# A change to a kernel

A Trainium2 kernel in Tile for eight cores. Each change is traced through the code before it is run; then its result is given, and at the end why.

## The inputs

From the reference program:

~~~python
kernel_name = 'mk_prb_d1_jaxref_r8_249ffe'
~~~

The reference program's inputs, by name, type and shape, before any split over the cores:

~~~text
L0_attn_u: bfloat16 [2, 2048, 128]
L0_attn_in_proj_w: bfloat16 [642, 128]
L0_attn_conv_w: bfloat16 [384, 1, 4]
L0_attn_conv_b: bfloat16 [384]
L0_attn_dt_bias: bfloat16 [2]
L0_attn_A_log: bfloat16 [2]
L0_attn_D_param: bfloat16 [2]
L0_attn_norm_w: bfloat16 [256]
L0_attn_out_proj_w: bfloat16 [128, 256]
L0_ffn_gate_w: bfloat16 [8, 128]
L0_ffn_w1: bfloat16 [8, 341, 128]
L0_ffn_w2: bfloat16 [8, 341, 128]
L0_ffn_w3: bfloat16 [8, 128, 341]
~~~

## The kernel

This version passes the check below.

~~~python
import contextlib
import numpy as np
import concourse.bass as bass
from concourse import mybir
BF = mybir.dt.bfloat16
F32 = mybir.dt.float32
ACT = mybir.ActivationFunctionType
ALU = mybir.AluOpType
ALL = ("core_a", "core_b", "hbm")
GROUPS = [list(range(8))]
M3 = (113, 113, 115)
BUFS = {"m": 2, "h1": 2, "h2": 2, "acc0": 1, "acc1": 1}
def input_shard_spec():
    return {
        "L0_ffn_w1": (ALL, None, None),
        "L0_ffn_w2": (ALL, None, None),
        "L0_ffn_w3": (ALL, None, None),
    }
def core_table():
    t = np.zeros((8, 128, 8), np.float32)
    for r in range(8):
        j = r % 4
        t[r, :, 0] = 1.0 if j > 0 else 0.0
        t[r, :, 1] = 1.0 if j > 0 else 0.0
        t[r, :, 2] = 1.0 if j > 1 else 0.0
        t[r, :, 3] = 1.0 if j > 2 else 0.0
        t[r, :, 4] = 1.0 - t[r, :, 2]
        t[r, :, 5] = 1.0 - t[r, :, 3]
    return t
def kernel(tc, ins, outs):
    nc = tc.nc
    pe, dve, act, pool, sp = nc.tensor, nc.vector, nc.scalar, nc.gpsimd, nc.sync
    u = ins["L0_attn_u"].rearrange("b l d -> (b l) d")
    ins = {k: (v[tuple(slice(None) for _ in v.shape)]) for k, v in ins.items()}
    win = ins["L0_attn_in_proj_w"]
    pid = nc.partition_id()
    table = nc.inline_tensor(core_table(), name="core_table")
    AP = bass.AP
    with (
        tc.sbuf_pool(name="sb", bufs=1) as sb,
        tc.sbuf_pool(name="rot", bufs=3) as rot,
        tc.psum_pool(name="ps", bufs=1) as ps,
        contextlib.ExitStack() as stack,
    ):
        walls = [sb.tile([128, 8, 2 * m + 128], BF, name=f"wall{j}") for j, m in enumerate(M3)]
        sall = sb.tile([128, 8, 130], BF, name="sall")
        bigs = [sb.tile([128, 8, 256], BF, name=f"big{h}") for h in range(2)]
        cc = stack.enter_context(tc.collective(replica_groups=GROUPS, shared_outs=[t[:] for t in (*walls, sall, *bigs)], sems=6))
        ET = mybir.EngineType
        stack.enter_context(tc.manual_schedule(engines={ET.Activation, ET.Pool, ET.PE, ET.DVE}))
        incs = []
        def send(k, dst, src):
            incs.append(cc.remote_dma_broadcast_einops(dst[:], src, remote_sem=cc.sems[k], repeat="R p f -> S p R f"))
        def arrived(k, dst):
            cc.wait_inc(cc.sems[k], incs[k], acquire=[dst[:]])
        def bank(name, tag="m"):
            return ps.tile([128, 512], F32, name=name, tag=tag, bufs=BUFS[tag])
        def bankb(name, tag="m"):
            return ps.tile([128, 1024], BF, name=name, tag=tag, bufs=BUFS[tag])
        def bcast_row(ap1d, n):
            return ap1d.unsqueeze(0).broadcast_to([128, n])
        alog = sb.tile([128, 2], BF, name="alog")
        act.dma_start(out=alog[:], in_=bcast_row(ins["L0_attn_A_log"], 2))
        wx = sb.tile([128, 3, 128], BF, name="wx")
        act.dma_start(out=wx[:], in_=win[256:640, :].rearrange("(p j) c -> p j c", j=3))
        cw = sb.tile([128, 3, 4], BF, name="cw")
        act.dma_start(out=cw[:], in_=ins["L0_attn_conv_w"].rearrange("(p j) o k -> p j (o k)", j=3))
        us = sb.tile([128, 5, 128], BF, name="us")
        pool.memset(us[:, 4, :], 0.0)
        onesb = sb.tile([128, 512], BF, name="onesb")
        dve.memset(onesb[:], 1.0)
        sp.dma_start(out=us[:, 0:4, :].rearrange("p (h j) c -> p h (j c)", h=2), in_=u[bass.ds(pid * 512, 512), :].rearrange("(h p j) c -> p h (j c)", h=2, j=2))
        sp.dma_start(out=us[0:3, 4, :], in_=u[bass.ds(((pid + 7) % 8) * 512 + 509, 3), :])
        tab = sb.tile([128, 8], F32, name="tab")
        sp.dma_start(out=tab[:], in_=table[bass.ds(pid, 1), :, :].rearrange("o p k -> p (o k)"))
        dg = sb.tile([10, 128], BF, name="dg")
        pool.dma_start(out=dg[0:2, :], in_=win[640:642, :])
        pool.dma_start(out=dg[2:10, :], in_=ins["L0_ffn_gate_w"][:, :])
        wz = sb.tile([128, 2, 128], BF, name="wz")
        w1n = sb.tile([115, 3, 128], BF, name="w1n")
        w2n = sb.tile([115, 3, 128], BF, name="w2n")
        w3n = sb.tile([128, 341], BF, name="w3n")
        for dst, src in ((w1n, ins["L0_ffn_w1"]), (w2n, ins["L0_ffn_w2"])):
            win3 = AP(tensor=src.tensor, offset=src.offset, ap=[[128, 115], [113 * 128, 3], [1, 128]])
            sp.dma_start(out=dst[:], in_=win3)
        sp.dma_start(out=w3n[:], in_=ins["L0_ffn_w3"][0, :, :])
        dtb = sb.tile([128, 2], BF, name="dtb")
        dve.memset(dtb[:], 0.0)
        sp.dma_start(out=dtb[0:1, :], in_=ins["L0_attn_dt_bias"].unsqueeze(0))
        cbr = sb.tile([128, 384], BF, name="cbr")
        dve.memset(cbr[:], 0.0)
        sp.dma_start(out=cbr[0:1, :], in_=ins["L0_attn_conv_b"].unsqueeze(0))
        sp.dma_start(out=wz[:], in_=win[0:256, :].rearrange("(p j) c -> p j c", j=2))
        dpar = sb.tile([128, 2], BF, name="dpar")
        sp.dma_start(out=dpar[:], in_=bcast_row(ins["L0_attn_D_param"], 2))
        cbc = sb.tile([128, 1], BF, name="cbc")
        for h in range(2):
            sp.dma_start(out=cbc[h * 64:(h + 1) * 64, :], in_=ins["L0_attn_conv_b"][320:384].unsqueeze(1))
        wo = sb.tile([128, 256], BF, name="wo")
        sp.dma_start(out=wo[:], in_=ins["L0_attn_out_proj_w"][:, :])
        nw = sb.tile([128, 2], BF, name="nw")
        sp.dma_start(out=nw[:], in_=ins["L0_attn_norm_w"].rearrange("(h p) -> p h", p=128))
        onesf = sb.tile([128, 128], F32, name="onesf")
        dve.memset(onesf[:], 1.0)
        epst = sb.tile([128, 1], F32, name="epst")
        dve.memset(epst[:], 1e-5)
        identb = sb.tile([128, 128], BF, name="identb")
        pool.affine_select(out=identb[:], in_=onesb[:, 0:128], pattern=[[1, 128]], compare_op=ALU.is_equal, fill=0.0, base=0, channel_multiplier=-1)
        wk = sb.tile([128, 3, 4, 128], BF, name="wk")
        def scale_taps(eng, j):
            eng.tensor_tensor(out=wk[:, j], in0=wx[:, j, :].unsqueeze(1).broadcast_to([128, 4, 128]), in1=cw[:, j, :].unsqueeze(2).broadcast_to([128, 4, 128]), op=ALU.mult)
        for j in range(3):
            scale_taps(pool, j)
        identf = sb.tile([128, 128], F32, name="identf")
        pool.affine_select(out=identf[:], in_=onesf[:], pattern=[[1, 128]], compare_op=ALU.is_equal, fill=0.0, base=0, channel_multiplier=-1)
        upf = sb.tile([128, 128], F32, name="upf")
        pool.affine_select(out=upf[:], in_=onesf[:], pattern=[[1, 128]], compare_op=ALU.is_ge, fill=0.0, base=0, channel_multiplier=-1)
        wss = [sb.tile([128, 2 * m + 128], BF, name=f"ws{j}") for j, m in enumerate(M3)]
        for j, m in enumerate(M3):
            pool.memset(wss[j][96:128, 2 * m:2 * m + 128], 0.0)
        iota = sb.tile([128, 8], F32, name="iota")
        pool.iota(iota[:], pattern=[[1, 8]], base=0, channel_multiplier=0, allow_small_or_imprecise_dtypes=True)
        def warmup(n):
            warm = bank("warm", "acc0")
            for _ in range(n):
                pe.matmul(warm[:], lhsT=onesb[:, 0:128], rhs=onesb[:], start=True, stop=True)
        warmup(7)
        aneg = sb.tile([128, 2], F32, name="aneg")
        act.activation(out=aneg[:], in_=alog[:], func=ACT.Exp)
        st6 = sb.tile([128, 5, 6], F32, name="st6")
        mv = sb.tile([128, 5, 2], F32, name="mv")
        for i in range(5):
            dve.bn_stats(st6[:, i, :], us[:, i, :])
        for i in range(5):
            dve.bn_aggr(mv[:, i, :], st6[:, i, :])
        rstd = sb.tile([128, 5], F32, name="rstd")
        act.activation(out=rstd[:], in_=mv[:, :, 1], func=ACT.Sqrt, bias=epst[:])
        ptu = bankb("ptu")
        for i in range(4):
            pe.transpose(ptu[:, i * 128:(i + 1) * 128], us[:, i, :], identb[:])
        ptd = bankb("ptd", "acc1")
        pe.transpose(ptd[:, 0:10], dg[:, :], identb[0:10, 0:10])
        dgT = sb.tile([128, 10], BF, name="dgT")
        act.copy(dgT[:], ptd[:, 0:10])
        uT = sb.tile([128, 512], BF, name="uT")
        act.copy(uT[:], ptu[:, 0:512])
        pg = bank("pg", "acc1")
        pgv = pg[:, 0:32].rearrange("p (i e) -> p i e", i=4)
        for i in range(4):
            pe.matmul(pgv[:, i, :], lhsT=uT[:, i * 128:(i + 1) * 128], rhs=dgT[:, 2:10], start=True, stop=True)
        pe.matmul(pg[:, 32:40], lhsT=onesb[:, 0:128], rhs=dgT[:, 2:10], start=True, stop=True)
        dve.tensor_scalar(out=aneg[:], in0=aneg[:], scalar1=-1.0, scalar2=None, op0=ALU.mult)
        unused = sb.tile([128, 1], F32, name="unused")
        act.activation(out=unused[:], in_=epst[:], func=ACT.Softplus)
        dve.reciprocal(out=rstd[:], in_=rstd[:])
        dve.tensor_tensor(out=rstd[:, 4:5], in0=rstd[:, 4:5], in1=tab[:, 0:1], op=ALU.mult)
        xn = sb.tile([128, 5, 128], BF, name="xn")
        for i in (4, 0, 1, 2, 3):
            dve.tensor_scalar(out=xn[:, i, :], in0=us[:, i, :], scalar1=mv[:, i, 0:1], scalar2=rstd[:, i:i + 1], op0=ALU.subtract, op1=ALU.mult)
        gs = sb.tile([128, 8], F32, name="gs")
        dve.tensor_copy(gs[:], pg[:, 32:40])
        lg = sb.tile([128, 4, 8], F32, name="lg")
        dve.tensor_tensor(out=lg[:], in0=gs[:].unsqueeze(1).broadcast_to([128, 4, 8]), in1=mv[:, 0:4, 0].unsqueeze(2).broadcast_to([128, 4, 8]), op=ALU.mult)
        dve.tensor_tensor(out=lg[:], in0=pgv, in1=lg[:], op=ALU.subtract)
        dve.tensor_tensor(out=lg[:], in0=lg[:], in1=rstd[:, 0:4].unsqueeze(2).broadcast_to([128, 4, 8]), op=ALU.mult)
        warmup(3)
        ptfs = []
        def expert_T(j):
            m = M3[j]
            pt = ps.tile([128, 384], BF, name=f"ptf{j}", tag="h2" if j else "m", bufs=2)
            pe.transpose(pt[:, 0:m], w1n[0:m, j, :], identb[0:m, 0:m])
            pe.transpose(pt[:, 128:128 + m], w2n[0:m, j, :], identb[0:m, 0:m])
            pe.transpose(pt[0:m, 256:384], w3n[:, j * 113:j * 113 + m], identb[:])
            src = pt[:, 0:256].rearrange("p (a b) -> p a b", a=2)[:, :, 0:m]
            act.copy(wss[j][:, 0:2 * m].rearrange("p (a b) -> p a b", a=2), src)
            act.copy(wss[j][0:m, 2 * m:2 * m + 128], pt[0:m, 256:384])
            send(j, walls[j], wss[j][:])
        expert_T(0)
        warmup(2)
        wT = sb.tile([128, 4, 384], BF, name="wT")
        for hf in range(2):
            pt = bankb("ptw", "h1")
            for kk in range(2):
                for j in range(3):
                    o = kk * 384 + j * 128
                    pe.transpose(pt[:, o:o + 128], wk[:, j, hf * 2 + kk, :], identb[:])
            o = wT[:, hf * 2:hf * 2 + 2, :].rearrange("c k (p j) -> c k j p", j=3)
            i = pt[:, 0:768].rearrange("c (k j p) -> c k j p", k=2, j=3)
            if hf:
                dve.tensor_copy(o, i)
            else:
                act.copy(o, i)
        ptx = bankb("ptx", "acc0")
        pe.transpose(ptx[:, 512:516], xn[0:4, 4, :], identb[0:4, 0:4])
        for i in range(4):
            pe.transpose(ptx[:, i * 128:(i + 1) * 128], xn[:, i, :], identb[:])
        xT = sb.tile([128, 516], BF, name="xT")
        act.copy(xT[:, 1:4], ptx[:, 512:515])
        for h in range(2):
            act.copy(xT[:, 4 + h * 256:260 + h * 256].rearrange("c (p j) -> c j p", j=2), ptx[:, h * 256:(h + 1) * 256].rearrange("c (j p) -> c j p", j=2))
        warmup(2)
        pdt = bank("pdt", "acc1")
        pdv = pdt[:, 0:8].rearrange("p (i h) -> p i h", h=2)
        pe.matmul(pdv, lhsT=onesb[:, 0:128], rhs=dtb[:].unsqueeze(1).broadcast_to([128, 4, 2]), start=True, stop=False, skip_group_check=True)
        for i in range(4):
            pe.matmul(pdv[:, i, :], lhsT=xT[:, 4 + i * 128:132 + i * 128], rhs=dgT[:, 0:2], start=False, stop=True, skip_group_check=True)
        dt = sb.tile([128, 2, 4], F32, name="dt")
        act.activation(out=dt[:], in_=pdv.rearrange("p i h -> p h i"), func=ACT.Softplus)
        dtA = sb.tile([128, 2, 4], F32, name="dtA")
        m8 = sb.tile([128, 4, 8], F32, name="m8")
        for i in range(4):
            dve.max(out=m8[:, i, :], in_=lg[:, i, :])
        ed = sb.tile([128, 4], F32, name="ed")
        dve.tensor_tensor(out=ed[:], in0=m8[:, :, 1], in1=m8[:, :, 0], op=ALU.subtract)
        dve.tensor_tensor(out=dtA[:], in0=dt[:], in1=aneg[:].unsqueeze(2).broadcast_to([128, 2, 4]), op=ALU.mult)
        pxs = {}
        def conv_xb(i):
            px = pxs[i] = bank("px", "h1" if i < 2 else "h2")
            for k in range(4):
                pe.matmul(px[:, 0:320], lhsT=xT[:, i * 128 + k + 1:i * 128 + k + 129], rhs=wT[:, k, 0:320], start=(k == 0), stop=False)
            pe.matmul(px[:, 0:320], lhsT=onesb[:, 0:128], rhs=cbr[:, 0:320], start=False, stop=True)
        ptz = bankb("ptz", "h2")
        for j in range(2):
            pe.transpose(ptz[:, j * 128:(j + 1) * 128], wz[:, j, :], identb[:])
        wzT = sb.tile([128, 256], BF, name="wzT")
        expert_T(1)
        act.copy(wzT[:].rearrange("c (p j) -> c j p", j=2), ptz[:, 0:256].rearrange("c (j p) -> c j p", j=2))
        expert_T(2)
        conv_xb(0)
        pcum = bank("pcum", "acc1")
        pe.matmul(pcum[:, 0:8], lhsT=upf[:], rhs=dtA[:].rearrange("p h i -> p (h i)"), start=True, stop=True)
        conv_xb(1)
        cum = sb.tile([128, 2, 4], F32, name="cum")
        dve.tensor_copy(cum[:], pcum[:, 0:8].rearrange("p (h i) -> p h i", h=2))
        ix = sb.tile([128, 4, 8], mybir.dt.uint32, name="ix")
        for i in range(4):
            dve.max_index(out=ix[:, i, :], in_max=m8[:, i, :], in_values=lg[:, i, :])
        ixf = sb.tile([128, 4, 2], F32, name="ixf")
        dve.tensor_copy(ixf[:], ix[:, :, 0:2])
        oh = sb.tile([128, 2, 4, 8], F32, name="oh")
        for k in range(2):
            dve.tensor_tensor(out=oh[:, k], in0=iota[:].unsqueeze(1).broadcast_to([128, 4, 8]), in1=ixf[:, :, k].unsqueeze(2).broadcast_to([128, 4, 8]), op=ALU.is_equal)
        act.activation(out=ed[:], in_=ed[:], func=ACT.Exp)
        L = sb.tile([128, 2, 4, 128], BF, name="L")
        Ld = sb.tile([128, 2, 4, 128], BF, name="Ld")
        Ec = sb.tile([128, 4, 128], F32, name="Ec")
        for h in range(2):
            pr = bank("pr")
            prv = pr[:].rearrange("p (i t) -> p i t", i=4)
            for i in range(4):
                pe.matmul(prv[:, i, :], lhsT=cum[:, h, i:i + 1].broadcast_to([128, 128]), rhs=identf[:], start=True, stop=True)
            ag = rot.tile([128, 4, 128], F32, name="ag", tag="ag", bufs=2)
            dve.tensor_tensor(out=ag[:], in0=prv, in1=cum[:, h, :].unsqueeze(2).broadcast_to([128, 4, 128]), op=ALU.subtract)
            act.activation(out=Ec[h * 64:(h + 1) * 64], in_=prv[h * 64:(h + 1) * 64], func=ACT.Exp)
            act.activation(out=L[:, h], in_=ag[:], func=ACT.Exp)
            if h == 0:
                tw = sb.tile([128, 2, 4], F32, name="tw")
                dve.tensor_scalar(out=tw[:, 1], in0=ed[:], scalar1=1.0, scalar2=None, op0=ALU.add)
                dve.reciprocal(out=tw[:, 0], in_=tw[:, 1])
                dve.tensor_tensor(out=tw[:, 1], in0=ed[:], in1=tw[:, 0], op=ALU.mult)
                for k in range(2):
                    dve.tensor_tensor(out=oh[:, k], in0=oh[:, k], in1=tw[:, k].unsqueeze(2).broadcast_to([128, 4, 8]), op=ALU.mult)
                route = sb.tile([128, 4, 8], BF, name="route")
                dve.tensor_tensor(out=route[:], in0=oh[:, 0], in1=oh[:, 1], op=ALU.add)
        conv_xb(2)
        conv_xb(3)
        c2w = sb.tile([128, 4, 2, 64], BF, name="c2w")
        for a in range(2):
            pool.tensor_copy(c2w[:, :, a, :], wT[:, :, 320:384])
        cbf = sb.tile([128, 1], F32, name="cbf")
        pool.tensor_copy(cbf[:], cbc[:])
        DI = sb.tile([128, 2, 128], BF, name="DI")
        for h in range(2):
            pool.tensor_tensor(out=DI[:, h, :], in0=identb[:], in1=dpar[:, h:h + 1].broadcast_to([128, 128]), op=ALU.mult)
        nw16 = sb.tile([128, 2], F32, name="nw16")
        pool.tensor_scalar(out=nw16[:], in0=nw[:], scalar1=16.0, scalar2=None, op0=ALU.mult)
        for h in range(2):
            pool.affine_select(out=L[:, h], in_=L[:, h], pattern=[[0, 4], [1, 128]], compare_op=ALU.is_ge, fill=0.0, base=0, channel_multiplier=-1)
            pool.tensor_tensor(out=Ld[:, h], in0=L[:, h], in1=dt[:, h, :].unsqueeze(2).broadcast_to([128, 4, 128]), op=ALU.mult)
        for k in range(3):
            arrived(k, walls[k])
        ptr = bankb("ptr")
        for i in range(4):
            pe.transpose(ptr[0:8, i * 128:(i + 1) * 128], route[:, i, :], identb[:])
        rT = sb.tile([8, 512], BF, name="rT")
        for h in range(2):
            dve.tensor_copy(rT[:, h * 256:(h + 1) * 256].rearrange("c (p j) -> c j p", j=2), ptr[0:8, h * 256:(h + 1) * 256].rearrange("c (j p) -> c j p", j=2))
        Rb = sb.tile([128, 8, 512], BF, name="Rb")
        for e in range(8):
            sp.dma_start(out=Rb[:, e, :], in_=rT[e:e + 1, :].unsqueeze(1).broadcast_to([1, 128, 512]))
        pc = bank("pc", "acc1")
        for k in range(4):
            pe.matmul(pc[:], lhsT=c2w[:, k].rearrange("p a b -> p (a b)"), rhs=xT[:, k + 1:k + 513], start=(k == 0), stop=(k == 3))
        xB = sb.tile([128, 4, 320], BF, name="xB")
        for i in range(4):
            act.activation(out=xB[:, i, :], in_=pxs[i][:, 0:320], func=ACT.Silu)
        C2 = sb.tile([128, 512], BF, name="C2")
        act.activation(out=C2[:], in_=pc[:], func=ACT.Silu, bias=cbf[:])
        sz = sb.tile([128, 2, 512], BF, name="sz")
        def gate_z(h):
            pz = bank("pz")
            pe.matmul(pz[:], lhsT=wzT[:, h * 128:(h + 1) * 128], rhs=xT[:, 4:516], start=True, stop=True)
            act.activation(out=sz[:, h, :], in_=pz[:], func=ACT.Silu)
        xrT = sb.tile([128, 8, 512], BF, name="xrT")
        units = [(hf, j, q) for hf in range(2) for j in range(3) for q in range(4)]
        accs = [None, None]
        live = {}
        def first(n):
            hf, j, q = units[n]
            m, wv = M3[j], walls[j]
            p1 = bank("p1", "h1")
            for e2 in range(2):
                pe.matmul(p1[0:m, e2 * 256:(e2 + 1) * 256], lhsT=wv[:, 2 * q + e2, 0:m], rhs=xT[:, 4 + hf * 256:260 + hf * 256], start=True, stop=True)
            s1 = rot.tile([128, 512], BF, name="s1", tag="s1", bufs=6)
            act.activation(out=s1[0:m, :], in_=p1[0:m, :], func=ACT.Silu)
            live[n] = s1
        def second(n):
            hf, j, q = units[n]
            m, wv = M3[j], walls[j]
            p2 = bank("p2", "h2")
            for e2 in range(2):
                pe.matmul(p2[0:m, e2 * 256:(e2 + 1) * 256], lhsT=wv[:, 2 * q + e2, m:2 * m], rhs=xrT[:, 2 * q + e2, hf * 256:(hf + 1) * 256], start=True, stop=True)
            a = rot.tile([128, 512], BF, name="a", tag="a", bufs=4)
            dve.tensor_tensor(out=a[0:m, :], in0=live[n][0:m, :], in1=p2[0:m, :], op=ALU.mult)
            live[n] = a
        def third(n):
            hf, j, q = units[n]
            m, wv = M3[j], walls[j]
            if accs[hf] is None:
                accs[hf] = ps.tile([128, 2, 128], F32, name="acc", tag=f"acc{hf}", bufs=1)
            av = live.pop(n)[:].rearrange("p (e t j) -> p e j t", e=2, j=2)
            for e2 in range(2):
                for jj in range(2):
                    pe.matmul(accs[hf][:, jj, :], lhsT=av[0:m, e2, jj, :], rhs=wv[0:m, 2 * q + e2, 2 * m:2 * m + 128],
                              start=(j == 0 and q == 0 and e2 == 0 and jj == 0), stop=(j == 2 and q == 3 and e2 == 1), skip_group_check=True)
        o = outs[0].rearrange("b l d -> (b l) d").rearrange("(r h p j) c -> h p r (j c)", r=8, h=2, j=2)
        def finish_half(hf):
            res = sb.tile([128, 2, 128], BF, name=f"res{hf}")
            dve.tensor_tensor(out=res[:], in0=t1[:, 2 * hf:2 * hf + 2], in1=accs[hf][:], op=ALU.add)
            send(4 + hf, bigs[hf], res[:].rearrange("p j c -> p (j c)"))
        def store_half(hf):
            arrived(4 + hf, bigs[hf])
            for q in range(2):
                sp.dma_start(out=o[hf][:, 4 * q:4 * q + 4, :], in_=bigs[hf][:, 4 * q:4 * q + 4, :])
        BT = sb.tile([64, 512], BF, name="BT")
        Bw = sb.tile([128, 4, 2, 64], BF, name="Bw")
        Mt = sb.tile([128, 2, 4, 128], BF, name="Mt")
        R = sb.tile([128, 3, 128], F32, name="R")
        pay = sb.tile([128, 130], BF, name="pay")
        pp = sb.tile([128, 4], F32, name="pp")
        R16 = sb.tile([128, 3, 128], BF, name="R16")
        CP = sb.tile([128, 512], BF, name="CP")
        pq = sb.tile([128, 4, 128], F32, name="pq")
        CE = sb.tile([128, 512], BF, name="CE")
        sel = sb.tile([128, 3, 130], BF, name="sel")
        cf = sb.tile([128, 4], F32, name="cf")
        sin = sb.tile([128, 128], F32, name="sin")
        sinb = sb.tile([128, 128], BF, name="sinb")
        yg = sb.tile([128, 2, 512], BF, name="yg")
        sq = sb.tile([128, 2, 512], BF, name="sq")
        woT = sb.tile([128, 2, 128], BF, name="woT")
        rr = sb.tile([128, 4], F32, name="rr")
        rsx = sb.tile([128, 4], F32, name="rsx")
        rsg = sb.tile([128, 4], mybir.dt.int32, name="rsg")
        rst = sb.tile([128, 4], F32, name="rst")
        t1 = sb.tile([128, 4, 128], F32, name="t1")
        held = {}
        def bt():
            ptb = bankb("ptb")
            for i in range(4):
                pe.transpose(ptb[0:64, i * 128:(i + 1) * 128], xB[:, i, 256:320], identb[:])
            act.copy(BT[:], ptb[0:64, 0:512])
        def weighted_b():
            for h in range(2):
                pool.tensor_tensor(out=Bw[:, :, h, :], in0=xB[:, :, 256:320], in1=Ld[:, h, :, 127].unsqueeze(2).broadcast_to([128, 4, 64]), op=ALU.mult)
        def decays():
            dve.memset(pp[:, 0:1], 1.0)
            dve.tensor_copy(pp[:, 1:2], Ec[:, 0, 127:128])
            for i in range(1, 3):
                dve.tensor_tensor(out=pp[:, i + 1:i + 2], in0=pp[:, i:i + 1], in1=Ec[:, i, 127:128], op=ALU.mult)
            dve.tensor_tensor(out=pay[:, 128:130].bitcast(F32), in0=pp[:, 3:4], in1=Ec[:, 3, 127:128], op=ALU.mult)
        def states():
            psS = bank("psS")
            for i in range(4):
                for h in range(2):
                    pe.matmul(psS[h * 64:(h + 1) * 64, i * 128:(i + 1) * 128], lhsT=Bw[:, i, h, :], rhs=xB[:, i, h * 128:(h + 1) * 128], start=True, stop=True)
            dve.tensor_copy(R[:, 0, :], psS[:, 0:128])
            for i in range(1, 4):
                dst = R[:, i, :] if i < 3 else pay[:, 0:128]
                dve.scalar_tensor_tensor(out=dst, in0=R[:, i - 1, :], scalar=Ec[:, i, 127:128], in1=psS[:, i * 128:(i + 1) * 128], op0=ALU.mult, op1=ALU.add)
            send(3, sall, pay[:])
            pool.tensor_copy(R16[:], R[:])
        def scaled_c():
            pool.tensor_tensor(out=CE[:], in0=C2[:], in1=Ec[:].rearrange("p i t -> p (i t)"), op=ALU.mult)
            pool.tensor_tensor(out=CP[:].rearrange("p (i t) -> p i t", i=4), in0=CE[:].rearrange("p (i t) -> p i t", i=4), in1=pp[:].unsqueeze(2).broadcast_to([128, 4, 128]), op=ALU.mult)
        def gram():
            pgm = held["pgm"] = bank("pgm")
            for i in range(4):
                pe.matmul(pgm[:, i * 128:(i + 1) * 128], lhsT=BT[:, i * 128:(i + 1) * 128], rhs=C2[0:64, i * 128:(i + 1) * 128], start=True, stop=True)
        def mix(h):
            dve.tensor_tensor(out=Mt[:, h], in0=Ld[:, h], in1=held["pgm"][:].rearrange("p (i t) -> p i t", i=4), op=ALU.mult)
            pool.tensor_tensor(out=Mt[:, h], in0=Mt[:, h], in1=DI[:, h, :].unsqueeze(1).broadcast_to([128, 4, 128]), op=ALU.add)
        def carry_in():
            arrived(3, sall)
            dve.tensor_copy(sel[:], sall[:, bass.ds((pid // 4) * 4, 3), :])
            selD = sel[:, :, 128:130].bitcast(F32)
            pool.tensor_scalar(out=cf[:, 3:4], in0=selD[:, 1, :], scalar1=tab[:, 2:3], scalar2=tab[:, 4:5], op0=ALU.mult, op1=ALU.add)
            pool.tensor_scalar(out=cf[:, 2:3], in0=selD[:, 2, :], scalar1=tab[:, 3:4], scalar2=tab[:, 5:6], op0=ALU.mult, op1=ALU.add)
            pool.tensor_scalar(out=cf[:, 1:2], in0=cf[:, 2:3], scalar1=tab[:, 2:3], scalar2=None, op0=ALU.mult)
            pool.tensor_scalar(out=cf[:, 0:1], in0=cf[:, 2:3], scalar1=cf[:, 3:4], scalar2=tab[:, 1:2], op0=ALU.mult, op1=ALU.mult)
        def carry_mix():
            dve.tensor_scalar(out=sin[:], in0=sel[:, 0, 0:128], scalar1=cf[:, 0:1], scalar2=None, op0=ALU.mult)
            dve.scalar_tensor_tensor(out=sin[:], in0=sel[:, 1, 0:128], scalar=cf[:, 1:2], in1=sin[:], op0=ALU.mult, op1=ALU.add)
            dve.scalar_tensor_tensor(out=sinb[:], in0=sel[:, 2, 0:128], scalar=tab[:, 3:4], in1=sin[:], op0=ALU.mult, op1=ALU.add)
        def local_outputs(h):
            py = held[h] = bank("py")
            hs = slice(h * 64, (h + 1) * 64)
            for i in range(4):
                pe.matmul(py[:, i * 128:(i + 1) * 128], lhsT=xB[:, i, h * 128:(h + 1) * 128], rhs=Mt[:, h, i, :], start=(i == 0), stop=False, skip_group_check=True)
            for i in range(1, 4):
                pe.matmul(py[:, i * 128:(i + 1) * 128], lhsT=R16[hs, i - 1, :], rhs=CE[hs, i * 128:(i + 1) * 128], start=False, stop=False, skip_group_check=True)
        def carried_outputs(h):
            hs = slice(h * 64, (h + 1) * 64)
            pe.matmul(held[h][:], lhsT=sinb[hs, :], rhs=CP[hs, :], start=False, stop=True, skip_group_check=True)
            dve.tensor_tensor(out=yg[:, h, :], in0=held[h][:], in1=sz[:, h, :], op=ALU.mult)
            pool.tensor_tensor(out=sq[:, h, :], in0=yg[:, h, :], in1=yg[:, h, :], op=ALU.mult)
        def out_weights():
            pto = bankb("pto")
            for h in range(2):
                pe.transpose(pto[:, h * 128:(h + 1) * 128], wo[:, h * 128:(h + 1) * 128], identb[:])
            for h in range(2):
                act.activation(out=woT[:, h, :], in_=pto[:, h * 128:(h + 1) * 128], func=ACT.Copy, scale=nw16[:, h:h + 1])
        def square_sums():
            pss = held["pss"] = bank("pss")
            sqv = sq[:].rearrange("p h (q t j) -> p h q j t", q=2, j=2)
            for i in range(4):
                for h in range(2):
                    pe.matmul(pss[:, i:i + 1], lhsT=sqv[:, h, i // 2, i % 2, :], rhs=onesb[:, 0:1], start=(h == 0), stop=(h == 1))
            dve.tensor_scalar(out=rsx[:], in0=pss[:, 0:4], scalar1=256e-5, scalar2=None, op0=ALU.add)
            dve.tensor_scalar(out=rsg[:], in0=rsx[:].bitcast(mybir.dt.int32), scalar1=1, scalar2=None, op0=ALU.logical_shift_right)
            dve.tensor_scalar(out=rr[:].bitcast(mybir.dt.int32), in0=rsg[:], scalar1=-1.0, scalar2=float(0x5F3759DF), op0=ALU.mult, op1=ALU.add)
        def newton():
            for _ in range(3):
                pool.tensor_tensor(out=rst[:], in0=rr[:], in1=rr[:], op=ALU.mult)
                pool.tensor_tensor(out=rst[:], in0=rst[:], in1=rsx[:], op=ALU.mult)
                pool.tensor_scalar(out=rst[:], in0=rst[:], scalar1=-0.5, scalar2=1.5, op0=ALU.mult, op1=ALU.add)
                pool.tensor_tensor(out=rr[:], in0=rr[:], in1=rst[:], op=ALU.mult)
        def project():
            pm = held["pm"] = bank("pm")
            ygv = yg[:].rearrange("p h (q t j) -> p h q j t", q=2, j=2)
            for i in range(4):
                for h in range(2):
                    pe.matmul(pm[:, i * 128:(i + 1) * 128], lhsT=ygv[:, h, i // 2, i % 2, :], rhs=woT[:, h, :], start=(h == 0), stop=(h == 1))
        def residual():
            for i in range(4):
                act.activation(out=pq[:, i, :], in_=held["pm"][:, i * 128:(i + 1) * 128], func=ACT.Copy, scale=rr[:, i:i + 1])
            pool.tensor_tensor(out=t1[:], in0=pq[:], in1=us[:, 0:4, :], op=ALU.add)
        def scaled(eng, *es):
            for e in es:
                eng.tensor_tensor(out=xrT[:, e, :], in0=xT[:, 4:516], in1=Rb[:, e, :], op=ALU.mult)
        weighted_b()
        gate_z(0)
        bt()
        gate_z(1)
        decays()
        scaled(dve, 0, 1)
        first(0)
        states()
        gram()
        scaled(pool, 6, 7)
        first(1)
        second(0)
        scaled(dve, 2, 3)
        out_weights()
        first(2)
        second(1)
        scaled(dve, 4, 5)
        scaled_c()
        first(3)
        mix(0)
        mix(1)
        plan = {
            3: [lambda: local_outputs(0)],
            4: [lambda: local_outputs(1)],
            5: [carry_in, carry_mix],
            7: [lambda: carried_outputs(0), lambda: carried_outputs(1)],
            9: [project],
            10: [square_sums, newton],
            14: [residual],
            17: [lambda: finish_half(0)],
            20: [lambda: store_half(0)],
        }
        AHEAD = 4
        for n in range(24):
            if n + AHEAD < 24:
                first(n + AHEAD)
            third(n)
            for f in plan.get(n, ()):
                f()
            if n + 2 < 24:
                second(n + 2)
        finish_half(1)
        store_half(1)
~~~

## The check

Each version is built for the chip and then run in the instruction-level simulator with its race detector on. The run must end, and the outputs must be finite and agree with the reference within bounds. A version can fail by a data race, a semaphore race, a deadlock, NaN or inf, wrong values, a read of memory that it has not written, or a refusal by the build. The simulator fills memory that was never written with NaN and refuses most reads of bytes that still belong to an earlier tile. Tile gives a tile its slot at its first write; tiles of one tag take their slots in the order in which the code first writes them, while other ready work may be reordered; a deadlock over slots is found when the kernel is built.

## Change 1, to the kernel above

~~~diff
--- before.py
+++ after.py
@@ -144,11 +144,6 @@
         act.copy(dgT[:], ptd[:, 0:10])
         uT = sb.tile([128, 512], BF, name="uT")
         act.copy(uT[:], ptu[:, 0:512])
-        pg = bank("pg", "acc1")
-        pgv = pg[:, 0:32].rearrange("p (i e) -> p i e", i=4)
-        for i in range(4):
-            pe.matmul(pgv[:, i, :], lhsT=uT[:, i * 128:(i + 1) * 128], rhs=dgT[:, 2:10], start=True, stop=True)
-        pe.matmul(pg[:, 32:40], lhsT=onesb[:, 0:128], rhs=dgT[:, 2:10], start=True, stop=True)
         dve.tensor_scalar(out=aneg[:], in0=aneg[:], scalar1=-1.0, scalar2=None, op0=ALU.mult)
         unused = sb.tile([128, 1], F32, name="unused")
         act.activation(out=unused[:], in_=epst[:], func=ACT.Softplus)
@@ -157,13 +152,6 @@
         xn = sb.tile([128, 5, 128], BF, name="xn")
         for i in (4, 0, 1, 2, 3):
             dve.tensor_scalar(out=xn[:, i, :], in0=us[:, i, :], scalar1=mv[:, i, 0:1], scalar2=rstd[:, i:i + 1], op0=ALU.subtract, op1=ALU.mult)
-        gs = sb.tile([128, 8], F32, name="gs")
-        dve.tensor_copy(gs[:], pg[:, 32:40])
-        lg = sb.tile([128, 4, 8], F32, name="lg")
-        dve.tensor_tensor(out=lg[:], in0=gs[:].unsqueeze(1).broadcast_to([128, 4, 8]), in1=mv[:, 0:4, 0].unsqueeze(2).broadcast_to([128, 4, 8]), op=ALU.mult)
-        dve.tensor_tensor(out=lg[:], in0=pgv, in1=lg[:], op=ALU.subtract)
-        dve.tensor_tensor(out=lg[:], in0=lg[:], in1=rstd[:, 0:4].unsqueeze(2).broadcast_to([128, 4, 8]), op=ALU.mult)
-        warmup(3)
         ptfs = []
         def expert_T(j):
             m = M3[j]
@@ -175,8 +163,13 @@
             act.copy(wss[j][:, 0:2 * m].rearrange("p (a b) -> p a b", a=2), src)
             act.copy(wss[j][0:m, 2 * m:2 * m + 128], pt[0:m, 256:384])
             send(j, walls[j], wss[j][:])
+        warmup(4)
         expert_T(0)
-        warmup(2)
+        pg = bank("pg", "acc1")
+        pgv = pg[:, 0:32].rearrange("p (i e) -> p i e", i=4)
+        for i in range(4):
+            pe.matmul(pgv[:, i, :], lhsT=uT[:, i * 128:(i + 1) * 128], rhs=dgT[:, 2:10], start=True, stop=True)
+        pe.matmul(pg[:, 32:40], lhsT=onesb[:, 0:128], rhs=dgT[:, 2:10], start=True, stop=True)
         wT = sb.tile([128, 4, 384], BF, name="wT")
         for hf in range(2):
             pt = bankb("ptw", "h1")
@@ -186,10 +179,7 @@
                     pe.transpose(pt[:, o:o + 128], wk[:, j, hf * 2 + kk, :], identb[:])
             o = wT[:, hf * 2:hf * 2 + 2, :].rearrange("c k (p j) -> c k j p", j=3)
             i = pt[:, 0:768].rearrange("c (k j p) -> c k j p", k=2, j=3)
-            if hf:
-                dve.tensor_copy(o, i)
-            else:
-                act.copy(o, i)
+            dve.tensor_copy(o, i)
         ptx = bankb("ptx", "acc0")
         pe.transpose(ptx[:, 512:516], xn[0:4, 4, :], identb[0:4, 0:4])
         for i in range(4):
@@ -198,7 +188,6 @@
         act.copy(xT[:, 1:4], ptx[:, 512:515])
         for h in range(2):
             act.copy(xT[:, 4 + h * 256:260 + h * 256].rearrange("c (p j) -> c j p", j=2), ptx[:, h * 256:(h + 1) * 256].rearrange("c (j p) -> c j p", j=2))
-        warmup(2)
         pdt = bank("pdt", "acc1")
         pdv = pdt[:, 0:8].rearrange("p (i h) -> p i h", h=2)
         pe.matmul(pdv, lhsT=onesb[:, 0:128], rhs=dtb[:].unsqueeze(1).broadcast_to([128, 4, 2]), start=True, stop=False, skip_group_check=True)
@@ -207,11 +196,6 @@
         dt = sb.tile([128, 2, 4], F32, name="dt")
         act.activation(out=dt[:], in_=pdv.rearrange("p i h -> p h i"), func=ACT.Softplus)
         dtA = sb.tile([128, 2, 4], F32, name="dtA")
-        m8 = sb.tile([128, 4, 8], F32, name="m8")
-        for i in range(4):
-            dve.max(out=m8[:, i, :], in_=lg[:, i, :])
-        ed = sb.tile([128, 4], F32, name="ed")
-        dve.tensor_tensor(out=ed[:], in0=m8[:, :, 1], in1=m8[:, :, 0], op=ALU.subtract)
         dve.tensor_tensor(out=dtA[:], in0=dt[:], in1=aneg[:].unsqueeze(2).broadcast_to([128, 2, 4]), op=ALU.mult)
         pxs = {}
         def conv_xb(i):
@@ -219,6 +203,15 @@
             for k in range(4):
                 pe.matmul(px[:, 0:320], lhsT=xT[:, i * 128 + k + 1:i * 128 + k + 129], rhs=wT[:, k, 0:320], start=(k == 0), stop=False)
             pe.matmul(px[:, 0:320], lhsT=onesb[:, 0:128], rhs=cbr[:, 0:320], start=False, stop=True)
+        conv_xb(0)
+        gs = sb.tile([128, 8], F32, name="gs")
+        dve.tensor_copy(gs[:], pg[:, 32:40])
+        lg = sb.tile([128, 4, 8], F32, name="lg")
+        dve.tensor_tensor(out=lg[:], in0=gs[:].unsqueeze(1).broadcast_to([128, 4, 8]), in1=mv[:, 0:4, 0].unsqueeze(2).broadcast_to([128, 4, 8]), op=ALU.mult)
+        dve.tensor_tensor(out=lg[:], in0=pgv, in1=lg[:], op=ALU.subtract)
+        dve.tensor_tensor(out=lg[:], in0=lg[:], in1=rstd[:, 0:4].unsqueeze(2).broadcast_to([128, 4, 8]), op=ALU.mult)
+        pcum = bank("pcum", "acc1")
+        pe.matmul(pcum[:, 0:8], lhsT=upf[:], rhs=dtA[:].rearrange("p h i -> p (h i)"), start=True, stop=True)
         ptz = bankb("ptz", "h2")
         for j in range(2):
             pe.transpose(ptz[:, j * 128:(j + 1) * 128], wz[:, j, :], identb[:])
@@ -226,12 +219,13 @@
         expert_T(1)
         act.copy(wzT[:].rearrange("c (p j) -> c j p", j=2), ptz[:, 0:256].rearrange("c (j p) -> c j p", j=2))
         expert_T(2)
-        conv_xb(0)
-        pcum = bank("pcum", "acc1")
-        pe.matmul(pcum[:, 0:8], lhsT=upf[:], rhs=dtA[:].rearrange("p h i -> p (h i)"), start=True, stop=True)
-        conv_xb(1)
         cum = sb.tile([128, 2, 4], F32, name="cum")
         dve.tensor_copy(cum[:], pcum[:, 0:8].rearrange("p (h i) -> p h i", h=2))
+        m8 = sb.tile([128, 4, 8], F32, name="m8")
+        for i in range(4):
+            dve.max(out=m8[:, i, :], in_=lg[:, i, :])
+        ed = sb.tile([128, 4], F32, name="ed")
+        dve.tensor_tensor(out=ed[:], in0=m8[:, :, 1], in1=m8[:, :, 0], op=ALU.subtract)
         ix = sb.tile([128, 4, 8], mybir.dt.uint32, name="ix")
         for i in range(4):
             dve.max_index(out=ix[:, i, :], in_max=m8[:, i, :], in_values=lg[:, i, :])
@@ -262,7 +256,13 @@
                     dve.tensor_tensor(out=oh[:, k], in0=oh[:, k], in1=tw[:, k].unsqueeze(2).broadcast_to([128, 4, 8]), op=ALU.mult)
                 route = sb.tile([128, 4, 8], BF, name="route")
                 dve.tensor_tensor(out=route[:], in0=oh[:, 0], in1=oh[:, 1], op=ALU.add)
+        conv_xb(1)
         conv_xb(2)
+        ptr = bankb("ptr")
+        for i in range(4):
+            pe.transpose(ptr[0:8, i * 128:(i + 1) * 128], route[:, i, :], identb[:])
+        rT = sb.tile([8, 512], BF, name="rT")
+        dve.tensor_copy(rT[:].rearrange("c (h p j) -> c h j p", h=2, j=2), ptr[0:8, 0:512].rearrange("c (h j p) -> c h j p", h=2, j=2))
         conv_xb(3)
         c2w = sb.tile([128, 4, 2, 64], BF, name="c2w")
         for a in range(2):
@@ -279,12 +279,6 @@
             pool.tensor_tensor(out=Ld[:, h], in0=L[:, h], in1=dt[:, h, :].unsqueeze(2).broadcast_to([128, 4, 128]), op=ALU.mult)
         for k in range(3):
             arrived(k, walls[k])
-        ptr = bankb("ptr")
-        for i in range(4):
-            pe.transpose(ptr[0:8, i * 128:(i + 1) * 128], route[:, i, :], identb[:])
-        rT = sb.tile([8, 512], BF, name="rT")
-        for h in range(2):
-            dve.tensor_copy(rT[:, h * 256:(h + 1) * 256].rearrange("c (p j) -> c j p", j=2), ptr[0:8, h * 256:(h + 1) * 256].rearrange("c (j p) -> c j p", j=2))
         Rb = sb.tile([128, 8, 512], BF, name="Rb")
         for e in range(8):
             sp.dma_start(out=Rb[:, e, :], in_=rT[e:e + 1, :].unsqueeze(1).broadcast_to([1, 128, 512]))
@@ -459,19 +453,16 @@
             for e in es:
                 eng.tensor_tensor(out=xrT[:, e, :], in0=xT[:, 4:516], in1=Rb[:, e, :], op=ALU.mult)
         weighted_b()
-        gate_z(0)
         bt()
-        gate_z(1)
         decays()
+        first(0)
         scaled(dve, 0, 1)
-        first(0)
         states()
         gram()
         scaled(pool, 6, 7)
         first(1)
         second(0)
         scaled(dve, 2, 3)
-        out_weights()
         first(2)
         second(1)
         scaled(dve, 4, 5)
@@ -480,13 +471,15 @@
         mix(0)
         mix(1)
         plan = {
+            0: [lambda: gate_z(0)],
+            1: [lambda: gate_z(1), out_weights],
             3: [lambda: local_outputs(0)],
-            4: [lambda: local_outputs(1)],
-            5: [carry_in, carry_mix],
-            7: [lambda: carried_outputs(0), lambda: carried_outputs(1)],
-            9: [project],
-            10: [square_sums, newton],
-            14: [residual],
+            4: [carry_in, lambda: local_outputs(1)],
+            6: [carry_mix],
+            8: [lambda: carried_outputs(0), lambda: carried_outputs(1)],
+            10: [project],
+            11: [square_sums, newton],
+            15: [residual],
             17: [lambda: finish_half(0)],
             20: [lambda: store_half(0)],
         }
~~~

### Trace

1. Hunks in order.
 - `pg`/`pgv` (tag `acc1`) and its five matmuls leave the place before `aneg`'s scaling.
 - `gs`, `lg` and `warmup(3)` leave the place after `xn`.
 - `warmup(4)` (tag `acc0`) comes before `expert_T(0)`; the `pg` block now follows `expert_T(0)`; `warmup(2)` goes.
 - Both `ptw` evacuations become `dve.tensor_copy(o, i)` (tag `h1`).
 - The `warmup(2)` after `xT` goes.
 - `m8` and `ed` leave the place before `dtA`.
 - `conv_xb(0)` (`h1`), then `gs`, `lg`, then `pcum` (`acc1`), now stand before `ptz`.
 - `m8` and `ed` reappear after `cum`.
 - `conv_xb(1)` and `ptr` (tag `m`) move; `rT` becomes one four-dimensional copy.
 - `gate_z`, `out_weights` and the plan numbers shift (tag `m`, `sz`, `woT`, `cf`, `sin`).

2. Moved `pg`. Its operands are `uT`, `dgT` and `onesb`. `act.copy(dgT[:], ptd[:, 0:10])` and `act.copy(uT[:], ptu[:, 0:512])` still stand earlier, so the operands are written. `pg` takes the single `acc1` slot (`"acc1": 1`) after `ptd`, whose only reader is the `dgT` copy. That handover is free.

3. The next `acc1` tile. The code's first-write order on the tag is `ptd`, `pg`, `pdt`, `pcum`, `pc`, then the `hf=1` accumulator. With one slot, `pdt` gets its slot only when every accessor of `pg` is done. The accessors of `pg` are its five matmuls and two Vector reads: `dve.tensor_copy(gs[:], pg[:, 32:40])` and `dve.tensor_tensor(out=lg[:], in0=pgv, in1=lg[:], op=ALU.subtract)`. Before the change both reads stood ahead of `pdt` and ahead of everything that needs `pdt`. Where do they stand now?

4. The new Vector order around there, as written:
 - `xn` in five pieces;
 - `wT` copy for `hf=0`, `wT` copy for `hf=1`;
 - `dtA`: `dve.tensor_tensor(out=dtA[:], in0=dt[:], in1=aneg[:]...)`;
 - `gs` copy, `lg` multiply, `lg` subtract, `lg` multiply;
 - `cum` copy, `m8`, `ed`.
 So both reads of `pg` come after `dtA` on the Vector engine.

5. What `dtA` needs. It reads `dt`, written by `act.activation(out=dt[:], in_=pdv.rearrange("p i h -> p h i"), func=ACT.Softplus)`. That reads `pdv`, a view of `pdt`. `pdt` is first written by `pe.matmul(pdv, lhsT=onesb[:, 0:128], rhs=dtb[:]...)`. That first write waits for the `acc1` slot held by `pg`.

6. The ring, run by hand:
 - PE: the `pdt` matmul waits for `pg`'s release.
 - Release of `pg`: waits for the `gs` copy and the `lg` subtract on Vector.
 - Vector: these stand behind `dtA`.
 - `dtA`: waits for `dt` on Scalar.
 - Scalar: the Softplus waits for the `pdt` matmuls.
 The ring closes. Could `gs` be hoisted over `dtA`? It has no data dependency on it, so a free scheduler could do so. But the kernel enters `tc.manual_schedule(engines={ET.Activation, ET.Pool, ET.PE, ET.DVE})`, which names DVE, PE and Activation. The code order is then the issue order on those three, and the Trainium skill's PSUM page states that the Vector queue is strict FIFO. An instruction behind a waiting one does not start. Nor can `pdt` be placed before `pg`, since tiles of a tag are first written in code order. The subtract also needs the `gs` product, which is itself behind `dtA`. The ring stands, and being over a slot it is met while the kernel is built.

7. Could `pdt` use another bank? `bank("pdt", "acc1")` passes `bufs=BUFS[tag]`, which is 1. Nothing else supplies a second slot.

8. Remaining places: `acc0`. The order is `warm` (7), `warm` (4), `ptx`, then the `hf=0` accumulator. `warm` has only PE accessors, which stand earlier in PE order. `ptx` is read by the `xT` copies, before `third(0)`. No ring here.

9. `h1`, two slots: `ptw`, `ptw`, `px` 0, `px` 1, then `p1`. `px` 0 needs the first `ptw` copy, which Vector runs before `dtA`. `p1` of `first(0)` needs `px` 0 read by the `xB` Silu, which is written earlier. `h2` runs `ptz`, `ptf1`, `ptf2`, `px` 2, `px` 3: `ptf2` waits for the two copies out of `ptf1`, which Scalar has before `expert_T(2)`. Both are in order.

10. `m`, two slots: `ptu`, `ptf0`, `pr`, `pr`, `ptr`, `ptb`, `psS`, `pgm`, `pz`, `pz`, `pto`, `py`, `py`, `pm`, `pss`.
 - `ptr` reads `route`, which Vector finishes in the `h == 0` trip.
 - `pgm` needs `ptb` read into `BT`, which Scalar has in `bt()` before `gram()`.
 - The second `pz`, at n = 1, needs either `pgm` read by `mix(0)` and `mix(1)`, both written before the loop, or the first `pz` read by its Silu, written at n = 0.
 - `py` 0 at n = 3 and `py` 1 at n = 4 hold both slots until n = 8; `pm` comes at 10 and `pss` at 11. No tag-`m` tile comes in between.

11. Data under new order. `sz` is written at n = 0 and 1, and read at n = 8. `woT` is written at n = 1 and read at n = 10. `cf` is written at n = 4 and `carry_mix` reads it at n = 6. `rr` is made at n = 11 and `residual` reads it at n = 15, ahead of `finish_half(0)` at 17. `m8` and `ed` precede `max_index` and the `ed` Exp.

12. The one-piece `rT` copy: 8 partitions, then 2 by 2 by 128 on both sides. Output element `h*256 + p*2 + j` takes input `h*256 + j*128 + p`, the same map as the two former copies. Vector reads bf16 from PSUM legally.

13. Weighing. Everything but the `acc1` order closes. The ring of steps 5 and 6 does not depend on timing: `dtA` is placed ahead of the last reads of `pg`, yet needs the tile that replaces `pg` in a one-slot tag. It is met before any value can be computed. The forecast is a deadlock over slots, reported when the kernel is built; the only doubt is whether the manual schedule might let Vector work be reordered.

Verdict before the run: it deadlocks (chance of passing: 4 in 100).

### Result

The version deadlocked.

~~~text
concourse.bass_interp.DeadlockException: Deadlock detected!
Tile pdt_274 (needed by I-275, InstMatmult from kernel.py::193) is waiting for a slot of tag 'acc1' of pool 'ps' (bufs=1); all of that tag's slots are held by pg_241.
If the tiles on a line above must be live at the same time, raise bufs= for their tag or give some of them another tag.
Core 0, ins I-276, InstMatmult from kernel.py::195 deadlocked waiting for instruction I-275, InstMatmult from kernel.py::193 to start in instruction I-276
Core 0, ins I-277, InstMatmult from kernel.py::195 deadlocked waiting for instruction I-276, InstMatmult from kernel.py::195 to start in instruction I-277
Core 0, ins I-277, InstMatmult from kernel.py::195 deadlocked waiting for instruction I-275, InstMatmult from kernel.py::193 to start in instruction I-277
Core 0, ins I-278, InstMatmult from kernel.py::195 deadlocked waiting for instruction I-276, InstMatmult from kernel.py::195 to start in instruction I-278
Core 0, ins I-279, InstMatmult from kernel.py::195 deadlocked waiting for instruction I-277, InstMatmult from kernels/tile_own_6
~~~

## Trying a fix

Step 6 found it: pdt_274, first written by I-275 at line 193, waits for the one acc1 slot that pg_241 holds. A repair must put both Vector reads of pg ahead of dtA; moving dtA down keeps the new places of pg and lg.

~~~diff
--- before.py
+++ after.py
@@ -197,5 +197,4 @@
         act.activation(out=dt[:], in_=pdv.rearrange("p i h -> p h i"), func=ACT.Softplus)
         dtA = sb.tile([128, 2, 4], F32, name="dtA")
-        dve.tensor_tensor(out=dtA[:], in0=dt[:], in1=aneg[:].unsqueeze(2).broadcast_to([128, 2, 4]), op=ALU.mult)
         pxs = {}
         def conv_xb(i):
@@ -211,4 +210,5 @@
         dve.tensor_tensor(out=lg[:], in0=pgv, in1=lg[:], op=ALU.subtract)
         dve.tensor_tensor(out=lg[:], in0=lg[:], in1=rstd[:, 0:4].unsqueeze(2).broadcast_to([128, 4, 8]), op=ALU.mult)
+        dve.tensor_tensor(out=dtA[:], in0=dt[:], in1=aneg[:].unsqueeze(2).broadcast_to([128, 2, 4]), op=ALU.mult)
         pcum = bank("pcum", "acc1")
         pe.matmul(pcum[:, 0:8], lhsT=upf[:], rhs=dtA[:].rearrange("p h i -> p (h i)"), start=True, stop=True)
~~~

Vector now reads pg behind only the two wT copies, whose transposes precede pdt on PE. The slot frees, the Softplus runs, and dtA still precedes its reader, the pcum matmul. No tile is added, so space is unchanged. The remaining risk is a second ring in the shifted plan, hidden so far; the orders of h1, h2, m and acc0 appear to close, so a pass is likely. Chance of passing: 90 in 100.

The patched version passed the check.

The run confirms that the ring is gone and that the later orders close in the check; the patched version was not run on a chip. The patch cures the fault for the check. "behind only the two `wT` copies" is false: the `xn` pieces precede too, and the `lg` multiply stands between the reads. `dtA` gives up its place ahead of the `lg` work; right after the subtract would also be a place. "A repair must put both Vector reads of pg ahead of dtA" is too strong: the message also names another tag as a way out. Raising `bufs=` is not open here, since the tags of the pool already take all eight PSUM banks.

## Why change 1 failed

The deciding rule is that a tile's slot is released only after all its accessors. It is a rule of Tile, matched by the message, which prints the slot wait and the stuck matmuls; the Vector half of the ring comes from the code. The kernel before the change was protected because both reads of `pg` stood before `dtA`.

On a chip. The build stops while the instructions are being ordered, so no program exists and nothing reaches a chip.

The trace in hindsight. Steps 3 to 6 decided it, and they hold.

Step 9 leaves out the `p2` tiles, which follow `px` 3 on `h2`; the order that it lists is the order of the code.

Step 13's doubt, whether Vector work might be reordered under the manual schedule, is settled for this build: no order that avoided the wait was found. The patched version keeps the order of the remaining places in steps 8 to 12, and its pass agrees with their closing.

To carry over. When accesses of a pooled tile are moved, check that on each manually ordered engine none of them stands behind an instruction that needs, directly or through other engines, the tile that waits for its slot. With one slot that is the tag's next tile.
